# A change to a kernel

A Trainium2 kernel in raw Bass. Each change is traced through the code before it is run; then its result is given, and at the end why.

## The inputs

From the reference program:

~~~python
kernel_name = 'mk_decoder_preln_d1_seqx_r4_8e77e9'
~~~

The reference program's inputs, by name, type and shape:

~~~text
x: float32 [32, 128, 512]
ctx_1024: float32 [32, 128, 256]
fside_BxSx2_0: float32 [32, 128, 2]
L0_attn_Wq: float32 [512, 512]
L0_attn_Wk: float32 [512, 512]
L0_attn_Wv: float32 [512, 512]
L0_attn_Wo: float32 [512, 512]
L0_xattn_Wq: float32 [512, 512]
L0_xattn_Wkv: float32 [256, 1024]
L0_xattn_Wout: float32 [512, 512]
L0_xattn_bout: float32 [512]
L0_ffn_wq_gate: int32 [1408, 512]
L0_ffn_s_gate: float32 [1408]
L0_ffn_wq_up: int32 [1408, 512]
L0_ffn_s_up: float32 [1408]
L0_ffn_wq_down: int32 [512, 1408]
L0_ffn_s_down: float32 [512]
~~~

## The kernel

This version passes the check below. Parts that the changes do not touch are left out, as marked.

~~~python
import math
from contextlib import ExitStack, contextmanager
import numpy as np
import concourse.bass as bass
from concourse import mybir
P = 128
B = 32
D = 512
KT = D // P
CD = 256
CKT = CD // P
H1, DK1 = 16, 32
H2, DK2 = 32, 16
HID = 1408
HT = HID // P
G = 4
# ... lines 17 to 29 left out
def shape_constants():
# ... lines 31 to 38 left out
    odd = (np.arange(P) // DK2) % 2
# ... lines 40 to 42 left out
def build_decoder(nc, x, ctx_in, pos, consts, wq1, wk1, wv1, wo1, wq2, wkv2, wo2, bout,
# ... lines 44 to 49 left out
    with es:
        shared_f, shared = two_types(nc, es, "shared", [P, 6, KT * D], fp32, fp32r)
        ident = es.enter_context(nc.sbuf_tensor("ident", [P, P], fp32))
        mhalf = es.enter_context(nc.sbuf_tensor("mhalf", [P, TPB], fp32))
        low_flag = es.enter_context(nc.sbuf_tensor("low_flag", [1, 1], i32))
        ffn = ffn_head_layout(shared_f, shared, i32, wg, wu, wd)
        ffn["low_flag"] = low_flag
        ffn["x2_out"] = es.enter_context(nc.semaphore("x2_stored"))
# ... lines 58 to 61 left out
PIECES = [(kind, j, min(2, HT - j)) for j in range(0, HT, 2) for kind in "gud"]
HEAD = 3
# ... lines 64 to 67 left out
def piece_source(n, wg, wu, wd):
    kind, j, m = PIECES[n]
# ... lines 70 to 72 left out
def piece_view(n, flat):
    kind, j, m = PIECES[n]
    return flat.rearrange("p (k n) -> p k n", k=m if kind == "d" else KT)
def two_types(nc, es, name, shape, fp32, fp32r):
    with ExitStack() as first:
        loaded = first.enter_context(nc.sbuf_tensor(f"{name}_loaded", shape, fp32))
    return loaded, es.enter_context(nc.sbuf_tensor(name, shape, fp32r))
# ... lines 80 to 93 left out
def attention_phase(nc, fp32, fp32r, ALU, ACT, AX, x, ctx_in, pos, consts,
                    wq1, wk1, wv1, wo1, wq2, wkv2, wo2, bout, x2_dram, shared_f, shared, ident, mhalf_c, ffn):
    es = ExitStack()
    with es:
        def sb(name, shape, dt=fp32):
            return es.enter_context(nc.sbuf_tensor(name, shape, dt))
        def sem(name):
            return es.enter_context(nc.semaphore(name))
# ... lines 102 to 114 left out
        one_c = sb("one_c", [P, 1])
# ... lines 116 to 128 left out
        v1 = sb("v1", [P, D])
        v2e, v2o = sb("v2e", [P, H2 // 2, 2, DK2]), sb("v2o", [P, H2 // 2, 2, DK2])
        prob = sb("prob", [P, G, G, P])
        probT = sb("probT", [P, G, G, P])
# ... lines 133 to 140 stand in the diff
        ve = {n: sb(f"ve{n}", [P, 1]) for n in (1, 2)}
        r0 = {n: sb(f"r0{n}", [P, 1]) for n in (1, 2)}
# ... lines 143 to 152 left out
        bank = [es.enter_context(nc.psum_tensor(f"bank{n}", [P, 512], fp32)) for n in range(8)]
        S = bank[0:G]
        PA, PB, PC, TC = bank[4:8]
        FZ = S
        w_in = {n: sem(f"w_{n}_loaded") for n, _, _, _ in WSRC}
# ... lines 158 to 167 left out
        zT_hi = {n: sem(f"z{n}T_hi_ready") for n in (1, 2)}
        zT_lo = {n: sem(f"z{n}T_lo_ready") for n in (1, 2)}
        cxT_hi, cxT_lo = sem("ctxT_hi_ready"), sem("ctxT_lo_ready")
        NAMES = ("q1", "k1", "q2", "k2")
# ... lines 172 to 175 left out
        rT_r = {n: sem(f"{n}T_ready") for n in NAMES}
        k2T_c = sem("k2T_copied")
        v1_r, v2_r = sem("v1_ready"), sem("v2_ready")
# ... lines 179 to 183 left out
        pTe_r = {n: sem(f"prob{n}T_even_ready") for n in (1, 2)}
        pTo_r = {n: sem(f"prob{n}T_odd_ready") for n in (1, 2)}
# ... lines 186 to 201 stand in the diff
        block = es.enter_context(nc.Block())
        def wait(eng, s, value):
            if not isinstance(value, int) or value > 0:
                eng.wait_ge(s, value)
        def is_first(q):
            return isinstance(q, int) and q == 0
        def kind(u):
# ... lines 209 to 211 left out
        def head(u, c, i):
            if u == "1":
# ... lines 214 to 219 stand in the diff
        L, M, N = B - 1, B - 2, B - 3
        def schedule(turn, fori, last):
# ... lines 222 to 230 left out
        def _(sp):
            sp.dma_start(xA[:, :], x[0, :, :]).then_inc(x_in, 16)
            for n, (name, src, k, m) in enumerate(WSRC):
                if n == 1:
                    sp.dma_start(pos_sb[:, :], pos).then_inc(pos_in, 16)
                if n == 2:
                    sp.dma_start(cst[:, :], consts).then_inc(c_in, 16)
                    sp.dma_start(bout_b[:, :], bout.partition_broadcast(P)).then_inc(c_in, 16)
                sp.dma_start(whole(name), src.rearrange("(k p) n -> p k n", p=P)).then_inc(w_in[name], 16)
# ... lines 240 to 246 stand in the diff
                        sp.dma_start(window[:, n, :], ffn["rows"][n][:, bass.ds((cq - 2) * STEP, WINDOW)]).then_inc(rng_in, 16)
                if sq is not None:
                    wait(sp, cxT_lo, sq)
                    sp.dma_start(cx[:, :, :], ctx_in[sq, :, :, :]).then_inc(cx_in, 16)
                    wait(sp, x1_r, sq)
                    sp.dma_start(xB[:, :], x[sq, :, :]).then_inc(xb_in, 16)
                if nz is not None and not is_first(nx):
                    sp.wait_ge(z_r[1], nz)
                    sp.dma_start(xA[:, :], x[nz, :, :]).then_inc(x_in, 16)
# ... lines 256 to 262 stand in the diff
                sp.dma_start(xB[:, :], x[L, :, :]).then_inc(xb_in, 16)
                load_ffn_head()
                for q in (N, M, L):
                    sp.wait_ge(x2_r, q + 1)
                    sp.dma_start(x2_dram[q, :, :], x2[:, :]).then_inc(x2_out, 16)
            def load_ffn_head():
                sp.wait_ge(rng_p, 1)
                sp.dma_start(rng_line[:, :], rng_col[:, :]).then_inc(rng_row, 16)
                sp.wait_ge(pj["v1"], B)
# ... lines 272 to 278 stand in the diff
            pool.memset(ident[:, :], 0.0).then_inc(c_zero, 1)
            pool.memset(causal[:, :, :], 0.0).then_inc(c_zero, 1)
# ... lines 281 to 284 left out
            pool.memset(one_c[:, :], 1.0).then_inc(c_zero, 1)
# ... lines 286 to 288 left out
            for r in range(G):
                rows = slice(32 * r, 32 * (r + 1))
                pool.wait_ge(c_ready, r + 1)
                pool.affine_select(out=causal[rows, :, :], in_=causal[rows, :, :], compare_op=ALU.is_ge, fill=NEG,
                                   base=0, pattern=[[32, G], [-1, P]], channel_multiplier=1).then_inc(c_ready, 1)
            pool.wait_ge(c_ready, G + 1)
# ... lines 295 to 299 left out
            def rope_sum(n, q):
                wait(pool, ab[n], q + 1)
# ... lines 302 to 310 stand in the diff
                pool.tensor_tensor(cxT_h[:, :, :], cx[:, :, :], one_c[:, :].unsqueeze(2).to_broadcast([P, CKT, P]),
                                   ALU.mult).then_inc(cxT_hi, 1)
                pool.wait_ge(cxT_hi, q + 1)
                pool.tensor_tensor(cxT_l[:, :, :], cx[:, :, :], cxT_h[:, :, :], ALU.subtract).then_inc(cxT_lo, 1)
            def key_pairs(q):
# ... lines 316 to 320 left out
                last.then_inc(rT_r["k2"], 1)
            def add_bias(q):
                pool.wait_ge(x1_r, q + 1)
                wait(pool, x2_r, q)
                pool.tensor_tensor(x1B[:, :], x1A[:, :], bout_b[:, :], ALU.add).then_inc(x1b_r, 1)
            def last():
# ... lines 327 to 334 left out
                pool.wait_ge(f_ve, 1)
                pool.tensor_tensor(fr0[:, :], fve[:, :], mhalf_c[:, :], ALU.pow).then_inc(f_rs, 1)
# ... lines 337 to 345 left out
            def turn(sq, cq, nx, nz, oq):
                if is_first(nx):
                    rope_sum("q1", nx)
                    rope_sum("k1", nx)
# ... lines 350 to 356 stand in the diff
                if cq is not None:
                    rope_sum("q2", cq)
# ... lines 359 to 365 stand in the diff
                if sq is not None:
                    ctx_low(1, sq)
                if nx is not None and cq is not None:
                    rope_sum("q1", nx)
                if sq is not None:
                    rough_rstd(2, sq)
                    if cq is not None:
                        rope_sum("k2", sq)
                if nx is not None and sq is not None:
# ... lines 375 to 382 stand in the diff
        @block.tensor
        def _(pe):
            def transpose4(dst, src, k=KT):
                for j in range(k):
                    last = nc.tensor.transpose(dst[:, j * P:(j + 1) * P], src(j), ident[:, :])
                return last
# ... lines 389 to 403 left out
            def scores1():
                for j in range(G):
                    for c in range(G):
                        rows = slice(32 * c, 32 * (c + 1))
                        nc.tensor.matmul(S[c][32 * j:32 * (j + 1), :], ident_b[rows, rows], causal[rows, j, :].unsqueeze(1).to_broadcast([32, G, P]),
                                         start=True, stop=False, skip_group_check=True)
                for j in range(KT):
                    for c in range(G):
                        rows = slice(DK1 * c, DK1 * (c + 1))
# ... lines 413 to 415 left out
            def scores2(u, groups=range(G)):
                for i in range(2):
                    j = 2 * (u == "2b") + i
                    for g in groups:
                        rows = slice(2 * DK2 * g, 2 * DK2 * (g + 1))
# ... lines 421 to 464 left out
            def columns(t):
                return lambda j: t[:, j * P:(j + 1) * P]
# ... lines 467 to 482 left out
            def project_k1(q):
                pe.wait_ge(rT_r["q1"], q + 1)
                project(PA, z1T_h, z1T_l, "k1", KT).then_inc(pj["k1"], 1)
            def first_projections():
                pe.wait_ge(zT_hi[1], 1)
                project(PA, z1T_h, z1T_l, "q1", KT, lo_ready=(zT_lo[1], 1), fresh=True).then_inc(pj["q1"], 1)
                project(TC, z1T_h, z1T_l, "k1", KT, fresh=True).then_inc(pj["k1"], 1)
                pe.wait_ge(zT_lo[1], 1)
                project(PC, z1T_h, z1T_l, "v1", KT, fresh=True).then_inc(pj["v1"], 1)
                pe.wait_ge(rot["q1"], 1)
                transpose4(PA, columns(RA["q1"])).then_inc(rT_d["q1"], 1)
                pe.wait_ge(rot["k1"], 1)
                transpose4(TC, columns(RA["k1"])).then_inc(rT_d["k1"], 1)
            def turn(sq, cq, nx, nz, oq):
                has_s, has_c, has_n, has_o = sq is not None, cq is not None, nx is not None, oq is not None
# ... lines 498 to 502 left out
                if has_s:
                    pe.wait_ge(rT_r["q1"], sq + 1)
                    pe.wait_ge(rT_r["k1"], sq + 1)
                    pe.sem_inc(gate, 1)
                    scores1()
                if is_first(sq):
                    pe.wait_ge(v1_r, 1)
                    transpose_z1(1)
                    project_q1(nx)
                    pe.wait_ge(cxT_lo, 1)
# ... lines 513 to 528 stand in the diff
                    project(PB, cn_h, cn_l, "o2", KT, lo_ready=(cn_lo[2], oq + 1), fresh=is_first(oq)).then_inc(pj["o2"], 1)
                if is_first(cq):
                    project(TC, cxT_h, cxT_l, "kv2", CKT, slice(D, 2 * D)).then_inc(pj["v2"], 1)
                if has_c:
                    pe.wait_ge(rot["q2"], cq + 1)
# ... lines 534 to 542 stand in the diff
                if has_c:
                    pe.wait_ge(rT_r["q2"], cq + 1)
                    pe.wait_ge(rT_r["k2"], cq + 1)
                    scores2("2a")
                if has_s:
                    pe.wait_ge(v1_r, sq + 1)
                    if is_first(sq):
# ... lines 550 to 561 stand in the diff
                    project_k1(nx)
                if has_s:
                    pe.wait_ge(cn_r[1], sq + 1)
                    project(PC, cn_h, cn_l, "o1", KT, lo_ready=(cn_lo[1], sq + 1), fresh=is_first(sq)).then_inc(pj["o1"], 1)
                if has_c:
                    transpose_prob("2a", cq)
                if has_n and has_c:
# ... lines 569 to 575 stand in the diff
                    scores2("2b")
                if has_n and has_c:
                    project_k1(nx)
                if has_c:
                    if has_o:
                        pe.wait_ge(x2_r, oq + 1)
                    pe.wait_ge(v2_r, cq + 1)
                    attend2("2a")
                if has_n:
                    if has_s:
                        pe.wait_ge(x1_r, sq + 1)
                    project_v1(range(V1_SPLIT))
# ... lines 588 to 600 stand in the diff
                    pe.wait_ge(z_r[2], sq + 1)
# ... lines 602 to 612 stand in the diff
                project(PA, z2T_h, z2T_l, "q2", KT, lo_ready=(zT_lo[2], q + 1)).then_inc(pj["q2"], 1)
            def project_o2(q):
                pe.wait_ge(cn_r[2], q + 1)
                project(PB, cn_h, cn_l, "o2", KT, lo_ready=(cn_lo[2], q + 1)).then_inc(pj["o2"], 1)
            def transpose_q2(q):
                pe.wait_ge(rot["q2"], q + 1)
                transpose4(PA, columns(RA["q2"])).then_inc(rT_d["q2"], 1)
            def transpose_bank(u, q, c):
                pe.wait_ge(p_r[kind(u)], G * nth(u, q) + c + 1)
                transpose4(S[c], lambda i: prob[:, c, i, :]).then_inc(pT_d[kind(u)], 1)
            def last():
                collect("2b", N)
                pe.wait_ge(rT_r["q1"], L + 1)
                pe.wait_ge(rT_r["k1"], L + 1)
                scores1()
# ... lines 628 to 639 stand in the diff
                attend1()
                pe.wait_ge(v2_r, M + 1)
                transpose_reciprocals(1, L)
                pe.wait_ge(rT_r["q2"], M + 1)
                pe.wait_ge(rT_r["k2"], M + 1)
                scores2("2a")
                pe.wait_ge(cxT_lo, L + 1)
                project(PA, cxT_h, cxT_l, "kv2", CKT, slice(0, D)).then_inc(pj["k2"], 1)
# ... lines 648 to 654 stand in the diff
                pe.wait_ge(z_r[2], L + 1)
                transpose4(PC, columns(z2)).then_inc(zT_d[2], 1)
# ... lines 657 to 659 left out
                pe.wait_ge(x2_r, N + 1)
                attend2("2a")
                transpose_bank("2b", M, 0)
                pe.wait_ge(zT_lo[2], L + 1)
                project(PC, cxT_h, cxT_l, "kv2", CKT, slice(D, 2 * D)).then_inc(pj["v2"], 1)
# ... lines 665 to 669 left out
                pe.wait_ge(rT_r["q2"], L + 1)
                pe.wait_ge(rT_r["k2"], L + 1)
# ... lines 672 to 684 left out
                pe.wait_ge(v2_r, L + 1)
# ... lines 686 to 688 left out
                for c in (1, 2, 3):
                    transpose_bank("2b", L, c)
# ... lines 691 to 697 stand in the diff
                ffn["some_low"] = pe.value_load(ffn["low_flag"][0:1, 0:1], min_val=0, max_val=1)
                pe.wait_ge(x2_r, M + 1)
                project_o2(L)
            def transpose_ffn_head():
                pe.wait_ge(f_z, 1)
# ... lines 703 to 710 left out
        def _(act):
            def split_high(names):
                for name in names:
                    act.wait_ge(w_in[name], 16)
                    nc.scalar.activation(WHI[name][:, :, :], whole(name), ACT.Copy).then_inc(w_hi, 1)
            def flat(t):
                return t[:, :, :].rearrange("p k t -> p (k t)")
            def z1T_high(q, src=PC):
                act.wait_ge(zT_d[1], q + 1)
                nc.scalar.activation(flat(z1T_h), src[:, :], ACT.Copy).then_inc(zT_hi[1], 1)
            def exponentials(u, q, banks=range(G)):
                rs = (rsum1, rsum2)[kind(u) - 1]
                if u != "2b" and 0 in banks:
                    wait(act, ri_r[kind(u)], q)
# ... lines 725 to 734 stand in the diff
            def copy_v2(q, src):
                act.wait_ge(pj["v2"], q + 1)
                v2p = src[:, :].rearrange("p (g a d) -> p g a d", a=2, d=DK2)
                nc.scalar.activation(v2e[:, :, 0, :], v2p[:, :, 0, :], ACT.Copy)
                nc.scalar.activation(v2o[:, :, 1, :], v2p[:, :, 1, :], ACT.Copy).then_inc(v2_r, 1)
            def copy_q2(q):
# ... lines 741 to 749 stand in the diff
                copy_reciprocals(1, L)
                split_ffn_piece(0)
                exponentials("2a", M)
                odd_copies("2a", M)
                act.wait_ge(zT_d[2], L + 1)
                nc.scalar.activation(flat(z2T_h), PC[:, :], ACT.Copy).then_inc(zT_hi[2], 1)
# ... lines 756 to 760 left out
                exponentials("2a", L)
                exponentials("2b", L)
                copy_bank("2b", L, 3)
                copy_reciprocals(2, L)
                for k in range(KT):
# ... lines 766 to 772 stand in the diff
                nc.scalar.activation(flat(qT1), PA[:, :], ACT.Copy).then_inc(rT_r["q1"], 1)
            def copy_bank(u, q, c):
                act.wait_ge(pT_d[kind(u)], G * nth(u, q) + c + 1)
                nc.scalar.activation(probT[:, c, :, :].rearrange("p g t -> p (g t)"), S[c][:, :], ACT.Copy).then_inc(pTb_r[c], 1)
            def odd_copies(u, q):
                for c in (1, 3):
                    act.wait_ge(pT_d[kind(u)], G * nth(u, q) + c + 1)
                    nc.scalar.activation(probT[:, c, :, :].rearrange("p g t -> p (g t)"), S[c][:, :], ACT.Copy).then_inc(pTo_r[kind(u)], 1)
            def copy_v1(q):
                act.wait_ge(pj["v1"], q + 1)
                nc.scalar.activation(v1[:, :], PC[:, :], ACT.Copy).then_inc(v1_r, 1)
# ... lines 784 to 808 stand in the diff
                if is_first(sq):
                    split_high(LATE[3:])
                if has_c:
                    exponentials("2b", cq)
                if is_first(nx):
                    copy_v1(nx)
                if has_n:
                    act.wait_ge(rT_d["k1"], nx + 1)
                    nc.scalar.activation(flat(kT1), (TC if is_first(nx) else PA)[:, :], ACT.Copy).then_inc(rT_r["k1"], 1)
                if is_first(nx):
# ... lines 819 to 824 stand in the diff
                if nz is not None:
                    z1T_high(nz, PA if has_s else PC)
                if has_n and has_s:
# ... lines 828 to 839 left out
        def _(dve):
            small = {"n": 0, "base": 0}
            def link(ins):
                small["n"] += 1
                ins.then_inc(dstep, 1)
                dve.wait_ge(dstep, small["base"] + small["n"])
            def flat(t):
# ... lines 847 to 853 stand in the diff
            def normalise(n, tile, z, q):
                t = nt[n]
                dve.wait_ge(rs_r[n], q + 1)
                link(nc.vector.scalar_tensor_tensor(out=t[:, 1:2], in0=r0[n][:, :], scalar=ve[n][:, :], in1=r0[n][:, :],
                                                    op0=ALU.mult, op1=ALU.mult))
                link(nc.vector.tensor_scalar(t[:, 2:3], t[:, 1:2], -0.5, 1.5, ALU.mult, ALU.add))
                link(nc.vector.tensor_tensor(t[:, 3:4], t[:, 2:3], r0[n][:, :], ALU.mult))
                wait(dve, zT_d[n], q)
                nc.vector.tensor_scalar(z[:, :], tile[:, :], mv[n][:, 0:1], t[:, 3:4], ALU.subtract, ALU.mult)\
                    .then_inc(z_r[n], 1)
            def rope(n, q, src, w, cos, sin, scale):
                h = D // w
                dve.wait_ge(pj[n], q + 1)
                wait(dve, rT_d[n], q)
                if n == "q1":
                    wait(dve, rot["k2"], q - 1)
                if n == "k2":
                    wait(dve, rot["q1"], min(q + 2, B) if isinstance(q, int) else q + 2)
                if n == "k1":
                    wait(dve, rot["q2"], q - 1)
                if n == "q2":
                    wait(dve, rot["k1"], min(q + 2, B) if isinstance(q, int) else q + 2)
# ... lines 876 to 884 left out
            def ffn_statistics(tiles):
                dve.wait_ge(f_xn, 16)
                for s in tiles:
                    last = nc.vector.bn_stats(fst[:, s, :], ffn["xn"][:, s, :])
                link(last)
# ... lines 890 to 897 stand in the diff
                link(nc.vector.tensor_tensor(fnt[:, 0, :], fve[:, :], fr0[:, :], ALU.mult))
                link(nc.vector.tensor_tensor(fnt[:, 1, :], fnt[:, 0, :], fr0[:, :], ALU.mult))
                link(nc.vector.tensor_scalar(fnt[:, 2, :], fnt[:, 1, :], -0.5, 1.5, ALU.mult, ALU.add))
                link(nc.vector.tensor_tensor(fnt[:, 3, :], fnt[:, 2, :], fr0[:, :], ALU.mult))
            def ffn_normalise():
# ... lines 903 to 905 left out
                last.then_inc(f_z, 1)
            cos1, sin1 = cst[:, 0:DK1].unsqueeze(1), cst[:, DK1:2 * DK1].unsqueeze(1)
            even, odd = cst[:, 2 * DK1:2 * DK1 + 1], cst[:, 2 * DK1 + 1:2 * DK1 + 2]
            def normalise_ctx(n, src, r):
                nc.vector.tensor_tensor(flat(cn_h), src[:, :], r[:, :], ALU.mult)
                nc.vector.tensor_tensor(flat(cn), src[:, :], r[:, :], ALU.mult).then_inc(cn_r[n], 1)
            def low(dst, src, hi, s):
                nc.vector.tensor_tensor(flat(dst), src, flat(hi), ALU.subtract).then_inc(s, 1)
            def row_maxima(u, q, banks):
                for c in banks:
                    dve.wait_ge(s_done[kind(u)], nth(u, q) + 1)
                    nc.vector.tensor_reduce(out=nmax[:, c, :], in_=S[c][:, :].rearrange("p (g k) -> p g k", g=G),
                                            op=ALU.max, axis=AX, negate=True).then_inc(nmax_r[kind(u)], 1)
            def even_copies(u, q):
                for c in (0, 2):
                    dve.wait_ge(pT_d[kind(u)], G * nth(u, q) + c + 2)
                    nc.vector.tensor_copy(probT[:, c, :, :].rearrange("p g t -> p (g t)"), S[c][:, :]).then_inc(pTe_r[kind(u)], 1)
            def z1T_low(q, src=PC):
                dve.wait_ge(zT_hi[1], q + 1)
# ... lines 925 to 942 stand in the diff
                dve.wait_ge(pj["o1"], q + 1)
                dve.wait_ge(xb_in, 16 * (q + 1))
                wait(dve, x1b_r, q)
                nc.vector.tensor_tensor(x1A[:, :], PC[:, :], xB[:, :], ALU.add).then_inc(x1_r, 1)
            def add_cross(q):
                dve.wait_ge(pj["o2"], q + 1)
                dve.wait_ge(x1b_r, q + 1)
                wait(dve, x2_out, 16 * q)
                nc.vector.tensor_tensor(x2[:, :], PB[:, :], x1B[:, :], ALU.add).then_inc(x2_r, 1)
            def key_pairs(q):
                dve.wait_ge(rT_d["k2"], q + 1)
                nc.vector.tensor_scalar(kT2[:, :, 0, :], TC[:, :].rearrange("p (k t) -> p k t", k=KT), even, None, ALU.mult)
                nc.vector.tensor_scalar(kT2[:, :, 1, :], TC[:, :].rearrange("p (k t) -> p k t", k=KT), odd, None, ALU.mult)\
                    .then_inc(rT_r["k2"], 1)
            def copy_bank(u, q, c):
                dve.wait_ge(pT_d[kind(u)], G * nth(u, q) + c + 1)
# ... lines 959 to 1028 left out
            def turn(sq, cq, nx, nz, oq):
                has_s, has_c, has_n, has_o = sq is not None, cq is not None, nx is not None, oq is not None
# ... lines 1031 to 1089 left out
                if has_n and has_s and has_c:
                    rope("k1", nx, PA, DK1, cos1, sin1, 1.0)
                if has_s:
                    normalise(2, x1A, z2, sq)
                if has_s:
# ... lines 1095 to 1103 stand in the diff
                if nz is not None and has_s:
                    z1T_low(nz, PA)
                if in_loop:
                    assert small["n"] == LOOP_STEPS
                    small["base"], small["n"] = 0, before["n"] + LOOP_STEPS * (B - 5)
# ... lines 1109 to 1167 left out
def ffn_phase(nc, fp32, fp32r, i32, ALU, ACT, x2_dram, wg, sg, wu, su, wd, sd, out, ident, mhalf, ffn):
    es = ExitStack()
    with es:
        def sb(name, shape, dt=fp32):
            return es.enter_context(nc.sbuf_tensor(name, shape, dt))
        def sem(name):
            return es.enter_context(nc.semaphore(name))
        T = TPB * P
        hi, lo, raw = list(ffn["hi"]), list(ffn["lo"]), [None] * HEAD
# ... lines 1177 to 1194 left out
        bank = [es.enter_context(nc.psum_tensor(f"fbank{n}", [P, 512], fp32)) for n in range(8)]
# ... lines 1196 to 1202 left out
        xn_in, xr_in, stored = sem("xn_loaded"), sem("xr_loaded"), sem("out_stored")
# ... lines 1204 to 1209 left out
        dstep, aggr = sem("f_vector_small_step"), sem("f_vector_aggregates")
        block = es.enter_context(nc.Block())
        def wait(eng, s, value):
            if not isinstance(value, int) or value > 0:
                eng.wait_ge(s, value)
# ... lines 1215 to 1258 left out
        def _(pe):
# ... lines 1260 to 1290 left out
            def program(nb, nx, first, low):
                w_split, head = (w_lo, 0) if low else (w_hi, HEAD)
# ... lines 1293 to 1425 left out
                nc.vector.scalar_tensor_tensor(out=lo[n], in0=ffn["raw"][n], scalar=ZERO_POINT, in1=hi[n],
                                               op0=ALU.subtract, op1=ALU.subtract).then_inc(w_lo, 1)
# ... lines 1428 to 1453 left out
~~~

## The check

Each version is built for the chip and then run in the instruction-level simulator with its race detector on. The run must end, and the outputs must be finite and agree with the reference within bounds. A version can fail by a data race, a semaphore race, a deadlock, NaN or inf, wrong values, a read of memory that it has not written, or a refusal by the build. The simulator fills memory that was never written with NaN and refuses most reads of bytes that still belong to an earlier tile. The race detector takes semaphore waits and drains, with what follows from them, as order. Queue order serves between TensorE's matmuls and transposes, except in the row-tile case below; on another engine it does not order a compute instruction's write after an earlier compute instruction's read, whatever the distance. It also counts as data races, when nothing orders them, two engines on one PSUM bank and 32-partition quadrant, reads included; two matmuls from different row tiles of one tiling mode into one bank and quadrant; and two Pool instructions in which different Q7 cores both read or both write the same 16 partitions, the cores being counted from each operand's start partition. A wait on an engine's compute instruction covers its earlier compute instructions. Most reads of SBUF or PSUM bytes last written under another tensor's name are refused, padding included.

## Change 1, to the kernel above

~~~diff
--- before.py
+++ after.py
@@ -133,8 +133,12 @@
         nmax = sb("nmax", [P, G, G])
         rsum1, rsum2 = sb("rsum1", [P, H1]), sb("rsum2", [P, H2])
         rinv1, rinv2 = sb("rinv1", [P, H1]), sb("rinv2", [P, H2])
-        rbc1, rbc2 = sb("rbc1", [P, H1, DK1]), sb("rbc2", [P, H2, DK2])
+        rbc = sb("rbc", [P, D])
+        rbc1, rbc2 = rbc[:, :].rearrange("p (h d) -> p h d", h=H1), rbc[:, :].rearrange("p (h d) -> p h d", h=H2)
         rT1, rT2 = sb("rT1", [P, D]), sb("rT2", [P, D])
+        rows1, rows2 = sb("rinv1_rows", [H1, P]), sb("rinv2_rows", [H2, P])
+        rows1_dram = nc.dram_tensor("rinv1_scratch", (H1, P), fp32, kind="Internal").ap()
+        rows2_dram = nc.dram_tensor("rinv2_scratch", (H2, P), fp32, kind="Internal").ap()
         cn, cn_h, cn_l = sb("cn", [P, KT, P]), sb("cn_h", [P, KT, P], fp32r), sb("cn_l", [P, KT, P], fp32r)
         st = {n: sb(f"st{n}", [P, 6]) for n in (1, 2)}
         mv = {n: sb(f"mv{n}", [P, 2]) for n in (1, 2)}
@@ -186,16 +190,18 @@
         pTb_r = [sem(f"prob2T_bank{c}_ready") for c in range(G)]
         av_d = {n: sem(f"attn_out{n}_done") for n in (1, 2)}
         ri_r = {n: sem(f"rinv{n}_ready") for n in (1, 2)}
-        rb_r = {n: sem(f"rinv{n}_spread") for n in (1, 2)}
+        rb_r = sem("rinv_spread")
         ri_d = {n: sem(f"rinv{n}T_done") for n in (1, 2)}
         riT_r = {n: sem(f"rinv{n}T_ready") for n in (1, 2)}
+        rw_r = {n: sem(f"rinv{n}_rows_ready") for n in (1, 2)}
+        rw_out = sem("rinv_rows_stored")
+        rT_in = {n: sem(f"rinv{n}T_loaded") for n in (1, 2)}
         cn_r = {n: sem(f"ctxn{n}_ready") for n in (1, 2)}
         cn_lo = {n: sem(f"ctxn{n}_lo_ready") for n in (1, 2)}
         x1_r, x1b_r, x2_r, x2_out = sem("x1_ready"), sem("x1_bout_ready"), sem("x2_ready"), ffn["x2_out"]
-        dstep, gate = sem("vector_small_step"), sem("tensor_gate")
-        aggr = sem("vector_aggregates")
-        f_xn, f_w = sem("ffn_x2_loaded"), [sem(f"ffn_piece{n}_loaded") for n in range(HEAD)]
-        f_mv, f_ve, f_rs, f_z = sem("ffn_mean_var_ready"), sem("ffn_var_eps_ready"), sem("ffn_rough_rstd_ready"), sem("ffn_z_ready")
+        dstep, gate = sem("vector_small_step"), sem("gate")
+        f_xn, f_w = sem("ffn_x2_loaded"), sem("ffn_pieces_loaded")
+        f_ve, f_rs, f_z = sem("ffn_var_eps_ready"), sem("ffn_rough_rstd_ready"), sem("ffn_z_ready")
         rng_in, rng_r = sem("range_window_loaded"), sem("range_window_reduced")
         rng_p, rng_row, rng_m, rng_flag = sem("range_partitions_ready"), sem("range_row_loaded"), sem("range_max_ready"), sem("low_flag_ready")
         f_zT, f_zTh = sem("ffn_zT_done"), sem("ffn_zT_hi_ready")
@@ -214,6 +220,11 @@
                 return G * i + c
             j, odd = 2 * (u == "2b") + i // 2, i % 2
             return 2 * (G * j + c) + odd
+        def sums_column(u, c, i):
+            if u == "1":
+                return G * c + i
+            j, odd = 2 * (u == "2b") + i // 2, i % 2
+            return KT * (2 * c + odd) + j
         HALVES = (slice(0, P // 2), slice(P // 2, P))
         ORDER = [w[0] for w in WSRC]
         EARLY, LATE = ORDER[:3], ORDER[3:]
@@ -240,7 +251,19 @@
                 if name == "kv2":
                     sp.wait_ge(z_r[1], 1)
                     sp.dma_start(xA[:, :], x[1, :, :]).then_inc(x_in, 16)
+            def broadcast_rows(n, q, stored):
+                rows, dram, dst = ((rows1, rows1_dram, rT1), (rows2, rows2_dram, rT2))[n - 1]
+                blocks = G * n
+                sp.wait_ge(rw_r[n], q + 1)
+                sp.dma_start(dram[:, :], rows[:, :]).then_inc(rw_out, 16)
+                sp.wait_ge(rw_out, 16 * stored)
+                for b in range(blocks):
+                    sp.dma_start(dst[P // blocks * b:P // blocks * (b + 1), :],
+                                 dram[KT * b:KT * (b + 1), :].rearrange("j t -> (j t)").partition_broadcast(P // blocks))\
+                        .then_inc(rT_in[n], 16)
             def turn(sq, cq, nx, nz, oq):
+                if oq is not None:
+                    broadcast_rows(2, oq, oq + sq + 1)
                 if sq is not None and cq is not None and not isinstance(sq, int):
                     sp.wait_ge(rng_r, cq - 1)
                     for n in range(3):
@@ -256,7 +279,10 @@
                 if oq is not None:
                     sp.wait_ge(x2_r, oq + 1)
                     sp.dma_start(x2_dram[oq, :, :], x2[:, :]).then_inc(x2_out, 16)
+                if sq is not None:
+                    broadcast_rows(1, sq, sq + 1 if oq is None else oq + sq + 2)
             def last():
+                broadcast_rows(2, N, N + L + 1)
                 sp.wait_ge(cxT_lo, L)
                 sp.dma_start(cx[:, :, :], ctx_in[L, :, :, :]).then_inc(cx_in, 16)
                 sp.wait_ge(x1_r, L)
@@ -272,7 +298,7 @@
                 sp.wait_ge(x2_out, 16 * (B - 3))
                 sp.dma_start(ffn["xn"], block_rows(x2_dram, 0)).then_inc(f_xn, 16)
                 for n in range(HEAD):
-                    sp.dma_start(ffn["raw"][n], ffn["source"][n]).then_inc(f_w[n], 16)
+                    sp.dma_start(ffn["raw"][n], ffn["source"][n]).then_inc(f_w, 16)
             schedule(turn, sp.Fori, last)
         @block.gpsimd
         def _(pool):
@@ -302,9 +328,15 @@
                 pool.tensor_tensor(RA[n][:, :], RA[n][:, :], RB[n][:, :], ALU.add).then_inc(rot[n], 1)
             def spread(n, q, r, tile, h, w):
                 wait(pool, ri_d[n], q)
+                if n == 2:
+                    pool.wait_ge(ri_d[1], B)
                 pool.wait_ge(ri_r[n], q + 1)
-                pool.tensor_tensor(tile[:, :, :], r[:, :].unsqueeze(2).to_broadcast([P, h, w]),
-                                   one_c[:, :].unsqueeze(2).to_broadcast([P, h, w]), ALU.mult).then_inc(rb_r[n], 1)
+                blocks = h // KT
+                for j in range(KT):
+                    last = pool.tensor_tensor(tile[:, blocks * j:blocks * (j + 1), :],
+                                              r[:, :].rearrange("p (b j) -> p b j", j=KT)[:, :, j:j + 1].to_broadcast([P, blocks, w]),
+                                              one_c[:, :].unsqueeze(2).to_broadcast([P, blocks, w]), ALU.mult)
+                last.then_inc(rb_r, 1)
             def split_ctx(q):
                 pool.wait_ge(cx_in, 16 * (q + 1))
                 wait(pool, pj["v2"], q)
@@ -350,7 +382,6 @@
                 if is_first(sq):
                     split_ctx(sq)
                     rope_sum("q1", nx)
-                    spread(1, sq, rinv1, rbc1, H1, DK1)
                     rope_sum("k2", sq)
                 if oq is not None:
                     ctx_low(2, oq)
@@ -359,7 +390,6 @@
                 if nz is not None:
                     rough_rstd(1, nz)
                 if sq is not None and cq is not None:
-                    spread(1, sq, rinv1, rbc1, H1, DK1)
                     split_ctx(sq)
                 if cq is not None:
                     add_bias(cq)
@@ -375,8 +405,6 @@
                     rope_sum("k1", nx)
                 if sq is not None:
                     key_pairs(sq)
-                if cq is not None:
-                    spread(2, cq, rinv2, rbc2, H2, DK2)
             rough_rstd(1, 0)
             pool.wait_ge(c_in, 32)
             schedule(turn, pool.Fori, last)
@@ -513,16 +541,13 @@
                     project(PB, cxT_h, cxT_l, "kv2", CKT, slice(0, D), fresh=True).then_inc(pj["k2"], 1)
                 if has_o:
                     attend2("2b")
-                    pe.wait_ge(rb_r[2], oq + 1)
-                    if has_c:
-                        pe.wait_ge(zT_hi[2], cq + 1)
-                        pe.wait_ge(zT_lo[2], cq + 1)
-                    transpose4(TC, columns(rbc2[:, :, :].rearrange("p h d -> p (h d)"))).then_inc(ri_d[2], 1)
                 if has_c:
                     pe.wait_ge(zT_hi[2], cq + 1)
                     if has_n:
                         pe.wait_ge(zT_hi[1], nx + 1)
                         pe.wait_ge(zT_lo[1], nx + 1)
+                    elif has_o:
+                        pe.wait_ge(rw_r[2], oq + 1)
                     project(PA, z2T_h, z2T_l, "q2", KT, lo_ready=(zT_lo[2], cq + 1), fresh=is_first(cq)).then_inc(pj["q2"], 1)
                 if has_o:
                     pe.wait_ge(cn_r[2], oq + 1)
@@ -534,9 +559,12 @@
                     transpose4(PA, columns(RA["q2"])).then_inc(rT_d["q2"], 1)
                 if has_s:
                     transpose_prob("1", sq)
+                    pe.wait_ge(ri_r[1], sq + 1)
+                    if has_c:
+                        pe.wait_ge(rT_r["q2"], cq + 1)
+                    nc.tensor.transpose((PA if has_c else TC)[0:H1, 0:P], rinv1[:, :], ident[:, :]).then_inc(ri_d[1], 1)
                 if has_c and not is_first(cq):
-                    if has_o:
-                        pe.wait_ge(riT_r[2], oq + 1)
+                    pe.wait_ge(zT_lo[2], cq + 1)
                     project(TC, cxT_h, cxT_l, "kv2", CKT, slice(D, 2 * D)).then_inc(pj["v2"], 1)
                 if has_s:
                     collect("1", sq)
@@ -550,12 +578,8 @@
                         pe.wait_ge(zT_hi[1], nx + 1)
                         pe.wait_ge(zT_lo[1], nx + 1)
                     attend1()
-                if has_s:
-                    pe.wait_ge(rb_r[1], sq + 1)
-                    if has_c:
-                        pe.wait_ge(v2_r, cq + 1)
-                    transpose4(TC, columns(rbc1[:, :, :].rearrange("p h d -> p (h d)"))).then_inc(ri_d[1], 1)
                 if has_n and has_c:
+                    pe.wait_ge(rw_r[1], sq + 1)
                     project_q1(nx)
                 if is_first(sq):
                     transpose_q1(nx)
@@ -569,7 +593,7 @@
                     transpose_q1(nx)
                 if has_s and has_c:
                     pe.wait_ge(cxT_lo, sq + 1)
-                    pe.wait_ge(riT_r[1], sq + 1)
+                    pe.wait_ge(v2_r, cq + 1)
                     project(TC, cxT_h, cxT_l, "kv2", CKT, slice(0, D)).then_inc(pj["k2"], 1)
                 if has_c:
                     collect("2a", cq)
@@ -588,13 +612,17 @@
                 if has_s:
                     pe.wait_ge(rot["k2"], sq + 1)
                     if is_first(sq):
-                        pe.wait_ge(riT_r[1], 1)
+                        pe.wait_ge(rw_r[1], 1)
                     transpose4(TC, columns(RA["k2"])).then_inc(rT_d["k2"], 1)
                 if has_n:
                     pe.wait_ge(rot["k1"], nx + 1)
                     transpose4(PA, columns(RA["k1"])).then_inc(rT_d["k1"], 1)
                 if has_c:
                     transpose_prob("2b", cq)
+                    pe.wait_ge(ri_r[2], cq + 1)
+                    if has_n:
+                        pe.wait_ge(rT_r["k1"], nx + 1)
+                    nc.tensor.transpose(PA[0:H2, 0:P], rinv2[:, :], ident[:, :]).then_inc(ri_d[2], 1)
                 if has_n:
                     project_v1(range(V1_SPLIT, len(V1_STEPS))).then_inc(pj["v1"], 1)
                 if has_s:
@@ -602,11 +630,14 @@
                     pe.wait_ge(k2T_c, sq + 1)
                     transpose4(TC, columns(z2)).then_inc(zT_d[2], 1)
                 if nz is not None:
-                    pe.wait_ge(rT_r["k1"], nx + 1)
+                    if has_c:
+                        pe.wait_ge(rw_r[2], cq + 1)
+                    else:
+                        pe.wait_ge(rT_r["k1"], nx + 1)
                     transpose_z1(nz, PA)
             def transpose_reciprocals(n, q):
                 tile = (rbc1, rbc2)[n - 1]
-                pe.wait_ge(rb_r[n], q + 1)
+                pe.wait_ge(rb_r, q - M + 2 if n == 2 else 1)
                 transpose4(TC, columns(tile[:, :, :].rearrange("p h d -> p (h d)"))).then_inc(ri_d[n], 1)
             def project_q2(q):
                 pe.wait_ge(zT_hi[2], q + 1)
@@ -628,12 +659,11 @@
                 attend2("2b")
                 pe.wait_ge(zT_hi[2], M + 1)
                 pe.wait_ge(zT_lo[2], M + 1)
-                transpose_reciprocals(2, N)
+                pe.wait_ge(rw_r[2], N + 1)
                 project_q2(M)
                 project_o2(N)
                 transpose_q2(M)
                 transpose_prob("1", L)
-                pe.wait_ge(riT_r[2], N + 1)
                 project(TC, cxT_h, cxT_l, "kv2", CKT, slice(D, 2 * D)).then_inc(pj["v2"], 1)
                 collect("1", L)
                 pe.wait_ge(v1_r, L + 1)
@@ -648,7 +678,7 @@
                 pe.wait_ge(cn_r[1], L + 1)
                 project(PC, cn_h, cn_l, "o1", KT, lo_ready=(cn_lo[1], L + 1)).then_inc(pj["o1"], 1)
                 pe.wait_ge(rot["k2"], L + 1)
-                pe.wait_ge(riT_r[1], L + 1)
+                pe.wait_ge(riT_r[1], 1)
                 transpose4(TC, columns(RA["k2"])).then_inc(rT_d["k2"], 1)
                 transpose_prob("2a", M)
                 pe.wait_ge(x1_r, L + 1)
@@ -691,7 +721,7 @@
                 collect_pair("2b", L, 0)
                 collect_pair("2b", L, 1)
                 attend2("2b", PC)
-                pe.wait_ge(riT_r[2], M + 1)
+                pe.wait_ge(riT_r[2], 1)
                 transpose_reciprocals(2, L)
                 transpose_ffn_head()
                 pe.wait_ge(rng_flag, 1)
@@ -725,10 +755,14 @@
                 for c in banks:
                     act.wait_ge(nmax_r[kind(u)], G * nth(u, q) + c + 1)
                     for i in range(G):
-                        h = head(u, c, i)
+                        h = sums_column(u, c, i)
                         last = nc.scalar.activation(prob[:, c, i, :], S[c][:, i * P:(i + 1) * P], ACT.Exp,
                                                     bias=nmax[:, c, i:i + 1], accum_out=rs[:, h:h + 1])
                     last.then_inc(p_r[kind(u)], 1)
+            def copy_rows(n, q, src):
+                act.wait_ge(ri_d[n], q + 1)
+                rows = (rows1, rows2)[n - 1]
+                nc.scalar.activation(rows[:, :], src[0:H1 * n, 0:P], ACT.Copy).then_inc(rw_r[n], 1)
             def copy_reciprocals(n, q):
                 act.wait_ge(ri_d[n], q + 1)
                 nc.scalar.activation((rT1, rT2)[n - 1][:, :], TC[:, :], ACT.Copy).then_inc(riT_r[n], 1)
@@ -741,9 +775,7 @@
                 act.wait_ge(rT_d["q2"], q + 1)
                 nc.scalar.activation(flat(qT2), PA[:, :], ACT.Copy).then_inc(rT_r["q2"], 1)
             def last():
-                exponentials("1", L, (0,))
-                copy_reciprocals(2, N)
-                exponentials("1", L, (1, 2, 3))
+                exponentials("1", L)
                 copy_q2(M)
                 odd_copies("1", L)
                 copy_v2(M, TC)
@@ -766,7 +798,7 @@
                     act.wait_ge(f_zT, k + 1)
                     nc.scalar.activation(ffn["zT_h"][:, k, :], FZ[k][:, :], ACT.Copy).then_inc(f_zTh, 1)
             def split_ffn_piece(n):
-                act.wait_ge(f_w[n], 16)
+                act.wait_ge(f_w, 16 * HEAD)
                 nc.scalar.activation(ffn["hi"][n], ffn["raw"][n], ACT.Copy, bias=-ZERO_POINT)
             def copy_q1(q):
                 act.wait_ge(rT_d["q1"], q + 1)
@@ -784,25 +816,19 @@
             def turn(sq, cq, nx, nz, oq):
                 has_s, has_c, has_n, has_o = sq is not None, cq is not None, nx is not None, oq is not None
                 if has_s:
-                    exponentials("1", sq, (0,))
-                if has_o:
-                    copy_reciprocals(2, oq)
-                if has_s:
-                    exponentials("1", sq, (1, 2, 3))
+                    exponentials("1", sq)
                 if has_c:
                     copy_q2(cq)
                 if has_s:
                     odd_copies("1", sq)
+                    copy_rows(1, sq, PA if has_c else TC)
                 if has_c:
                     copy_v2(cq, TC)
-                    exponentials("2a", cq, (0,))
-                if has_s:
-                    copy_reciprocals(1, sq)
                 if is_first(sq):
                     copy_q1(nx)
                     split_high(LATE[2:3])
                 if has_c:
-                    exponentials("2a", cq, (1, 2, 3))
+                    exponentials("2a", cq)
                     odd_copies("2a", cq)
                 if has_n and not is_first(sq):
                     copy_q1(nx)
@@ -819,6 +845,7 @@
                     nc.scalar.activation(tables[:, 1:2], mhalf_c[:, 0:1], ACT.Exp)
                 if has_c:
                     odd_copies("2b", cq)
+                    copy_rows(2, cq, PA)
                 if has_s:
                     act.wait_ge(zT_d[2], sq + 1)
                     nc.scalar.activation(flat(z2T_h), TC[:, :], ACT.Copy).then_inc(zT_hi[2], 1)
@@ -847,7 +874,7 @@
                 return t[:, :, :].rearrange("p k t -> p (k t)")
             def statistics(n, tile, q):
                 link(nc.vector.bn_stats(st[n][:, :], tile[:, :]))
-                dve.sem_inc(aggr, 1)
+                dve.sem_inc(gate, 1)
                 nc.vector.bn_aggr(mv[n][:, :], st[n][:, :]).then_inc(mv_r[n], 1)
                 dve.wait_ge(mv_r[n], q + 1)
                 nc.vector.tensor_scalar(ve[n][:, :], mv[n][:, 1:2], EPS, None, ALU.add).then_inc(ve_r[n], 1)
@@ -890,8 +917,7 @@
             def ffn_aggregate():
                 for s in range(TPB):
                     last = nc.vector.bn_aggr(fmv[:, s, :], fst[:, s, :])
-                last.then_inc(f_mv, 1)
-                dve.wait_ge(f_mv, 1)
+                link(last)
                 nc.vector.tensor_scalar(fve[:, :], fmv[:, :, 1], EPS, None, ALU.add).then_inc(f_ve, 1)
             def ffn_scales():
                 dve.wait_ge(f_rs, 1)
@@ -925,18 +951,27 @@
                 low(z1T_l, src[:, :], z1T_h, zT_lo[1])
             def row_sums(q):
                 dve.wait_ge(p_r[1], G * (q + 1))
-                wait(dve, rb_r[1], q)
+                wait(dve, ri_d[1], q)
                 nc.vector.reciprocal(rinv1[:, :], rsum1[:, :]).then_inc(ri_r[1], 1)
             def row_sums2(q):
                 dve.wait_ge(p_r[2], 2 * G * (q + 1))
-                wait(dve, rb_r[2], q)
+                if isinstance(q, int) and q == L:
+                    dve.wait_ge(rb_r, 2)
+                else:
+                    wait(dve, ri_d[2], q)
                 nc.vector.reciprocal(rinv2[:, :], rsum2[:, :]).then_inc(ri_r[2], 1)
             def context1(q):
-                dve.wait_ge(riT_r[1], q + 1)
+                if isinstance(q, int) and q == L:
+                    dve.wait_ge(riT_r[1], 1)
+                else:
+                    dve.wait_ge(rT_in[1], 16 * G * (q + 1))
                 dve.wait_ge(av_d[1], q + 1)
                 normalise_ctx(1, PC, rT1)
             def context2(q, src):
-                dve.wait_ge(riT_r[2], q + 1)
+                if isinstance(q, int) and q >= M:
+                    dve.wait_ge(riT_r[2], q - M + 1)
+                else:
+                    dve.wait_ge(rT_in[2], 32 * G * (q + 1))
                 dve.wait_ge(av_d[2], 2 * q + 2)
                 normalise_ctx(2, src, rT2)
             def add_self(q):
@@ -1095,9 +1130,8 @@
                     dve.wait_ge(rT_d["k2"], sq + 1)
                     nc.vector.tensor_copy(RA["k2"][:, :], TC[:, :]).then_inc(k2T_c, 1)
                 if has_c:
+                    row_sums2(cq)
                     even_copies("2b", cq)
-                if has_c:
-                    row_sums2(cq)
                 if has_s:
                     dve.wait_ge(zT_hi[2], sq + 1)
                     low(z2T_l, TC[:, :], z2T_h, zT_lo[2])
~~~

### Trace

**Step 1. Hunks in order.**
- SBUF: `rbc1`/`rbc2` become views of one `rbc`; `rows1` [16,128], `rows2` [32,128] and two DRAM scratches are new.
- Semaphores: `rb_r` becomes one, `f_w` one, `aggr` and `f_mv` go; `rw_r` (2), `rw_out`, `rT_in` (2) are new.
- `sums_column` sets a new column order in `rsum`.
- SP: `broadcast_rows` at turn start (n=2), turn end (n=1) and in `last`; one `f_w`.
- Pool: `spread` permutes columns and leaves `turn`.
- TensorE: two small transposes of `rinv` into PA (TC on the first trip) replace full ones into TC; waits move.
- ScalarE: `copy_rows`; exponentials undivided; `copy_reciprocals` only in `last`.
- VectorE: `gate` for `aggr`, `link` for `f_mv`, new waits in `row_sums`, `row_sums2`, `context1`, `context2`; `row_sums2` before `even_copies("2b")`.

**Step 2. Space and semaphore count.** One 2 KiB tile goes and two 512 B tiles come, so SBUF shrinks by 1 KiB per partition. Semaphores: removed are one `rb_r`, `aggr`, two of three `f_w`, and `f_mv`, five in all; added are five. The total is unchanged.

**Step 3. Is each head's sum still matched to its head?** For n=1, bank c and position i hold head 4i+c, stored at column 4c+i. The transpose gives row 4c+i. The broadcast puts rows 4b..4b+3, flattened as (j t), on partitions 32b..32b+31, so partition block b and column block j get head 4j+b. Feature 128j+32b+d belongs to head 4j+b. For n=2 the head is 8j+(2c+odd), the column 4(2c+odd)+j, and partitions 16b.. of block j hold head 8j+b. Both agree. In `spread`, tile index `blocks*j+b` takes r[4b+j], the same inverse, so `last` agrees also.

**Step 4. DMA counts.** `blocks = G*n` gives 4 and 8 DMAs, 64 and 128 increments a turn. `context1` waits `16 * G * (q + 1)` = 64(q+1); `context2` waits `32 * G * (q + 1)` = 128(q+1). Only complete totals are waited for, so the shared-semaphore trap that the Trainium skill's DMA page describes needs a later batch to begin early; step 5 covers that. For `rw_out`: sq=0 waits 16; sq=1, oq none, waits 32; sq=2, oq=0 waits 16·3 at the start (stores 1:0, 1:1, 2:0) and 16·4 at the end. In `last`, N+L+1 = 29+31+1 = 61: 30 stores of n=2 and 31 of n=1. All match.

**Step 5. May a later batch overwrite `rows`, the DRAM scratch or `rT` too early?** The next store of n=1 waits `rw_r[1]`, from ScalarE after `ri_d[1]`, from TensorE, which in the previous turn waited `cn_r[1], sq + 1`. That comes from `normalise_ctx` after the `rT_in[1]` wait, so the old broadcast had landed and `rT1` had been read. For n=2, TensorE waits `cn_r[2], oq + 1` before this turn's transpose of `rinv2`; the same chain holds. `rows` rewritten by ScalarE follows `ri_d`, hence the old store too.

**Step 6. PA and the rinv1 transpose.** PA last held the q2 transpose, read by `copy_q2`; `pe.wait_ge(rT_r["q2"], cq + 1)` closes it. ScalarE then reads PA in `copy_rows(1)`, and the next PA writer, `project_q1`, follows `pe.wait_ge(rw_r[1], sq + 1)`. At sq=0 the target is TC, whose k1 reader finished at `rT_r["k1"]`; the next TC write, the k2 transpose, waits `rw_r[1], 1`.

**Step 7. PA and the rinv2 transpose.** Before it, `rT_r["k1"]` covers the kT1 copy. After it, `transpose_z1(nz, PA)` waits `rw_r[2], cq + 1`. With nz none, the next PA use is in `last`: `pe.wait_ge(rw_r[2], N + 1)` stands before `project_q2(M)`. Within turns, `zT_hi[1]`/`zT_lo[1]` cover the z1 readers. No engine pair meets on PA quadrant 0.

**Step 8. TC waits removed with the big transposes.** The v2 projection now overwrites z2T directly. ScalarE's read is covered by `zT_hi[2]`, VectorE's by the new `pe.wait_ge(zT_lo[2], cq + 1)`, or on the first cq by those waits ahead of q2. The k2 projection overwrites v2 after the new `v2_r` wait. In `last`, the zT waits stay before v2, `v2_r` before `transpose_reciprocals(1, L)`, and `riT_r[1], 1` before k2.

**Step 9. Rinv reuse and the tail counts.** `row_sums(q)` waits `ri_d[1] >= q`, which the transpose of q-1 meets. `row_sums2(M)` waits 30, met by cq 0..29. `row_sums2(L)` must follow Pool's read of rinv2(M): `rb_r >= 2`, where Pool's `spread` order 1:L, 2:M, 2:L gives 1, 2, 3. TensorE waits 1, 2, 3 likewise. The shared `rbc` is rewritten for 2:M only after `ri_d[1] >= B`, that is, after TensorE read it; 2:L waits `ri_d[2] >= 31`. `riT_r[2]` gives 1 and 2 against `q - M + 1`. That Pool order sits in omitted lines, but the waits on `ri_d[1]` and `ri_d[2]` fit no other one.

**Step 10. Could the queues lock?** TensorE now waits `ri_r[1]` before `scores2("2a")`. `row_sums` needs from this turn only the exponentials, but its place in VectorE's turn is in omitted lines; a place behind the 2a maxima would lock, and the printed lines show neither. ScalarE reaches `copy_rows(1)` after `odd_copies("1")`, whose transposes precede the wait. For n=2, `row_sums2` now precedes `even_copies("2b")`; it needs `p_r[2]` only, and TensorE's 2b transposes need no even copy.
SP waits `x2_r, oq + 1` before `broadcast_rows(1, sq)`, so VectorE must add the cross output before `context1`; that order is omitted as well. On TensorE o2 is projected well before attend1, and `rT_in[2]` is issued at the start of the turn, which feeds it without a cycle.

**Step 11. Small places.** `gate` is raised by two engines, and no printed line waits on it. `f_w` at 48 is the sum of all three loads. `link(last)` in `ffn_aggregate` orders the statistics; it runs in the tail, so `LOOP_STEPS` is untouched. The transpose operands are [128,16] and [128,32] fp32 with the full identity, output at partition 0, and ScalarE may read PSUM. Pool's four writes use the same partitions per core, so no cores cross.

**Step 12. Weighing.** No printed line yields a race, a stale read or a wrong head. The riskiest new access is the broadcast into `rT1`/`rT2` over VectorE's previous read, closed by the `cn_r` wait on TensorE ahead of the next `ri_d`. The residual risk is a lock from VectorE's unseen order. The forecast is a pass.

Verdict before the run: it passes the check (chance of passing: 75 in 100).

### Result

The version passed the check. It also gave the right result on a Trainium2 chip.

## Why change 1 passed

A near version was refused by the build:

~~~text
AssertionError: ran out of SBUF while allocating tensor range_line (dt.float32[1, 128]); need 512B, have 60B (base=229284, top=229344)
  line 1482, in kernel: build_decoder(nc, t["x"], t["ctx"], t["pos"], t["consts"], t["wq1"], t["wk1"], t["wv1"], t["wo1"],
  line 59, in build_decoder: attention_phase(nc, fp32, fp32r, ALU, ACT, AX, x, ctx_in, pos, consts,
  line 150, in attention_phase: rng_line, rng_max = sb("range_line", [1, P]), sb("range_max", [1, 1])
  line 99, in sb: return es.enter_context(nc.sbuf_tensor(name, shape, dt))
~~~

From that version to this one (the hunks that bear on the fault; 11 others are left out):

~~~diff
--- before.py
+++ after.py
@@ -134,5 +134,6 @@
         rsum1, rsum2 = sb("rsum1", [P, H1]), sb("rsum2", [P, H2])
         rinv1, rinv2 = sb("rinv1", [P, H1]), sb("rinv2", [P, H2])
-        rbc1, rbc2 = sb("rbc1", [P, H1, DK1]), sb("rbc2", [P, H2, DK2])
+        rbc = sb("rbc", [P, D])
+        rbc1, rbc2 = rbc[:, :].rearrange("p (h d) -> p h d", h=H1), rbc[:, :].rearrange("p (h d) -> p h d", h=H2)
         rT1, rT2 = sb("rT1", [P, D]), sb("rT2", [P, D])
         rows1, rows2 = sb("rinv1_rows", [H1, P]), sb("rinv2_rows", [H2, P])
@@ -329,4 +329,6 @@
             def spread(n, q, r, tile, h, w):
                 wait(pool, ri_d[n], q)
+                if n == 2:
+                    pool.wait_ge(ri_d[1], B)
                 pool.wait_ge(ri_r[n], q + 1)
                 blocks = h // KT
~~~

The change could most easily have broken on SBUF space. It adds `rows1` and `rows2`, each 128 fp32 = 512 B per partition. The allocator reserves a tile's bytes on all 128 partitions even when the tile has fewer rows.

The near version kept `rbc1` and `rbc2` as two tiles of 2048 B each. It was refused at `range_line`: 512 B needed, 60 B left (229344 − 229284). The message names the tile that did not fit, not the cause. The space comes from `rbc = sb("rbc", [P, D])`, of which `rbc1` and `rbc2` are now views. That frees 2048 B, so by that sum 2108 B remain at `range_line`. Against the kernel before the change, SBUF use falls by 2048 − 1024 = 1024 B.

Sharing the bytes brings a new hazard: the n=2 spread overwrites what TensorE reads for n=1. `pool.wait_ge(ri_d[1], B)` closes it. `ri_d[1]` reaches 32 only when `transpose_reciprocals(1, L)` has finished, after 31 small transposes in the turns. The second n=2 spread waits for `ri_d[2]` at 31, after M's transpose. A version with the shared tile but without that wait was not run. The deciding rule, that the tiles must fit, comes from the message.

The trace in hindsight. The forecast was right. Step 2 decided it with the 1 KiB saving, and Step 9 with the lifetime of the shared `rbc`; both recount correctly, as do the 61 stores in Step 4.

Step 10 is false in "it needs `p_r[2]` only": `row_sums2` also waits for `ri_d[2]` at q, or for `rb_r` at 2 when q is L. Inside a turn, the previous turn's transpose meets that wait.

Step 10 left VectorE's order open, since it stands in left-out lines; the passing check shows no deadlock, and the chip run gave the right result. Step 9's Pool order also rests on left-out lines, although the printed waits imply it. Step 12 named the broadcast into `rT1`/`rT2` as the riskiest access; the near run points at space instead.

To carry over. When a change adds small tiles to a nearly full SBUF and pays for them by merging two buffers into one, add up the bytes per partition, reserved whatever the row count, and then find the wait that holds the second user's write until the first user's read is done.
